# A change to a kernel

A Trainium2 kernel in raw Bass. Each change is traced through the code before it is run; then its result is given, and at the end why.

## The inputs

From the reference program:

~~~python
kernel_name = 'mk_gps_d1_gnn_r8_85d112'
~~~

The reference program's inputs, by name, type and shape:

~~~text
x: float32 [1250, 1024]
src: int32 [40000]
dst: int32 [40000]
L0_gnn_rms_w: float32 [1024]
L0_gnn_W_down: float32 [1024, 256]
L0_gnn_Wl: float32 [256, 256]
L0_gnn_Wr: float32 [256, 256]
L0_gnn_att: float32 [4, 64]
L0_gnn_W_up: float32 [256, 1024]
L0_mix_Wq: float32 [1024, 1024]
L0_mix_bq: float32 [1024]
L0_mix_Wk: float32 [1024, 1024]
L0_mix_bk: float32 [1024]
L0_mix_Wv: float32 [1024, 1024]
L0_mix_bv: float32 [1024]
L0_mix_Wo: float32 [1024, 1024]
L0_mix_bo: float32 [1024]
L0_ffn_gate_w: float32 [512, 1024]
L0_ffn_up_w: float32 [512, 1024]
L0_ffn_down_w: float32 [1024, 512]
L0_ffn_s_in: float32 [1]
L0_ffn_s_in_down: float32 [1]
~~~

## The kernel

This version passes the check below. Parts that the changes do not touch are left out, as marked.

~~~python
from contextlib import ExitStack
import concourse.bass as bass
from concourse import mybir
ALU = mybir.AluOpType
ACT = mybir.ActivationFunctionType
AX = mybir.AxisListType
F32 = mybir.dt.float32
I32 = mybir.dt.int32
BF16 = mybir.dt.bfloat16
F32R = mybir.dt.float32r
ds = bass.ds
N, D = 1250, 1024
E = 40000
HID, HEADS = 256, 4
DH = HID // HEADS
FF = 512
P = 128
# ... lines 18 to 23 stand in the diff
GP = 4
NPAIR = -(-(NT + NC - 1) // GP) * GP
NG = NPAIR // GP
PB = 3
XW = HID + HEADS
PANELS = D // P
TILES = [(0, 417), (417, 417), (834, 416)]
SLOTS = 5
# ... lines 32 to 34 left out
PAD_DST = 4000.0
# ... lines 36 to 38 left out
assert NC * C == N and NJ * PERJ + 1 == NG and NPAIR <= PB * P
class Tensors:
    pass
class Steps:
    def __init__(self, eng, sem):
        self.eng, self.sem, self.base, self.n = eng, sem, 0, 0
    def mark(self, ins):
        self.n += 1
        ins.then_inc(self.sem, 1)
        return self.base + self.n
    def wait(self, value=None):
        self.eng.wait_ge(self.sem, self.base + self.n if value is None else value)
    def do(self, ins):
        self.mark(ins)
        self.wait()
def allocate(nc, ctx):
    k = Tensors()
    def sb(name, shape, dt=F32):
        return ctx.enter_context(nc.sbuf_tensor(name, shape, dt))
    k.src_list = nc.dram_tensor("src_list", (ROWS, TE), I32, kind="Internal").ap()
    k.dst_list = nc.dram_tensor("dst_list", (ROWS, TE), I32, kind="Internal").ap()
    k.xl_rows = nc.dram_tensor("xl_rows", (N, XW), F32, kind="Internal").ap()
    k.local_rows = nc.dram_tensor("local_rows", (PB * P, TE), BF16, kind="Internal").ap()
    k.chunk_list = nc.dram_tensor("chunk_list", (PB, P), I32, kind="Internal").ap()
    k.xn_t = sb("xn_t", [P, KC, N])
# ... lines 64 to 66 left out
    parts = k.parts = sb("parts", [P, NC * 2 * HID])
    k.xr_parts = parts[0:C, :].bitcast(F32R).rearrange("p (c s w) -> p c s w", c=NC, s=2)
    k.sums = parts[:, 0:PB * P * EXTW].rearrange("p (i w) -> p i w", w=EXTW)
    k.xl_keep = sb("xl_keep", [C, NC, XW])
    k.self_score = sb("self_score", [C, NC, HEADS])
    k.src_idx = sb("src_idx", [P, PB * P], I32)
    k.dst_local = sb("dst_local", [P, PB * P])
    k.key_t = sb("key_t", [P, PB, TE])
    k.chunk_row = sb("chunk_row", [1, PB * P], I32)
    k.score = sb("score", [P, PB * P, HEADS])
# ... lines 77 to 83 left out
    k.w_tile = k.score[:, :, :].rearrange("p (a i) h -> p a (i h)", a=3)
    k.work = parts[:, PB * P * EXTW:PB * P * EXTW + 3 * 512].rearrange("p (a i) -> p a i", a=3)
    return k
def allocate_late(nc, ctx, k):
# ... lines 88 to 93 left out
    k.gnn_t = sb("gnn_t", [P, 2, N])
def prepare(nc, a, k):
    xn_t, big, ident, ident_b, xr_parts, xl_keep = k.xn_t, k.big, k.ident, k.ident_b, k.xr_parts, k.xl_keep
    self_score, src_idx, dst_local, key_t, chunk_row, att_b = k.self_score, k.src_idx, k.dst_local, k.key_t, k.chunk_row, k.att_b
    kv, bias_qkv, part_iota, src_list, dst_list, xl_rows = k.kv, k.bias_qkv, k.part_iota, k.src_list, k.dst_list, k.xl_rows
    local_rows, chunk_list, x_all = k.local_rows, k.chunk_list, k.x_all
    with ExitStack() as ctx:
        def S(name, shape, dt=F32):
            return ctx.enter_context(nc.sbuf_tensor(name, shape, dt))
        def ps(name, shape, dt=F32, ctx=ctx):
            return ctx.enter_context(nc.psum_tensor(name, shape, dt))
        def sem(name, ctx=ctx):
            return ctx.enter_context(nc.semaphore(name))
        wd = S("wd", [P, KC, HID])
        wlr = S("wlr", [P, 2, 2 * HID])
        rms_col = S("rms_col", [P, KC])
        ones = S("ones", [P, P])
        stats = S("stats", [C, NC, 2, 6])
        mean_var = S("mean_var", [C, NC, 2])
        sm = S("sm", [C, 8, NC])
        rstd = S("rstd", [C, NC])
        rn = S("rn", [C, NC])
        xd = S("xd", [C, HID])
        xd_t = S("xd_t", [P, 2, C])
        xr = S("xr", [C, 2, HID])
        prod = S("prod", [C, HID])
        att06 = S("att06", [P, HID])
# ... lines 121 to 129 stand in the diff
        chunk_of = S("chunk_of", [P, PB])
        chunk_125 = S("chunk_125", [P, PB])
        cmp9 = S("cmp9", [P, NC - 1])
        nine = S("nine", [P, NC - 1])
        tile_of = S("tile_of", [P, PB])
        tile_i = S("tile_i", [P, PB], I32)
        chunk_i = S("chunk_i", [P, PB], I32)
        rows_d = S("rows_d", [P, PB, TE], I32)
        rows_s = S("rows_s", [P, PB, TE], I32)
        rows_df = S("rows_df", [P, PB, TE])
        rows_sf = S("rows_sf", [P, PB, TE])
        local_t = S("local_t", [P, PB, TE])
        local_b = S("local_b", [P, PB, TE], BF16)
        valid = S("valid", [P, PB, TE])
        pad_i = S("pad_i", [1, 2, 512], I32)
        ps_t = ps("ps_t", [P, 2, 2, 512], ctx=ctx)
        ps_d = ps("ps_d", [P, 512], ctx=ctx)
# ... lines 147 to 152 stand in the diff
        s_list = sem("s_list", ctx)
        s_pad = sem("s_pad", ctx)
        s_dsti = sem("s_dsti", ctx)
        s_v = sem("s_v", ctx)
        s_a = sem("s_a", ctx)
        s_g = sem("s_g", ctx)
        s_sq = sem("s_sq", ctx)
        s_root = sem("s_root", ctx)
# ... lines 161 to 175 left out
        s_cnt = sem("s_cnt", ctx)
        s_cntp = sem("s_cntp", ctx)
        s_tile = sem("s_tile", ctx)
        s_rows = sem("s_rows", ctx)
        s_local = sem("s_local", ctx)
        s_lt = sem("s_lt", ctx)
        s_lst = sem("s_lst", ctx)
        s_crow = sem("s_crow", ctx)
# ... lines 184 to 190 stand in the diff
                sp.dma_start(wlr[:, :, 0:HID], a["L0_gnn_Wl"].rearrange("(k p) n -> p k n", p=P)).then_inc(s_w, 16)
                sp.dma_start(wlr[:, :, HID:], a["L0_gnn_Wr"].rearrange("(k p) n -> p k n", p=P)).then_inc(s_w, 16)
                sp.dma_start(rms_col[:, :], a["L0_gnn_rms_w"].rearrange("(k p) -> p k", p=P), allow_slow_non_contiguous=True).then_inc(s_w, 16)
# ... lines 194 to 206 stand in the diff
                sp.dma_start(chunk_row[:, :], chunk_list.rearrange("(a b) p -> a (b p)", a=1)).then_inc(s_crow, 16)
                sp.wait_ge(s_local, 1)
                sp.dma_start(local_rows.rearrange("(b p) t -> p b t", b=PB), local_b[:, :, :]).then_inc(s_crow, 16)
                for c in range(NC):
                    sp.wait_ge(s_rowx, c + 1)
                    sp.dma_start(xl_rows[C * c:C * c + C, :], xl_keep[:, c, :]).then_inc(s_store[c % 2], 16)
                sp.wait_ge(s_crow, 48)
                sp.wait_ge(s_list, 64)
                for i in range(2):
                    sp.wait_ge(s_store[i], 16 * (NC // 2))
# ... lines 217 to 224 stand in the diff
                nc.gpsimd.tensor_copy(ident_b[:, :], ident[:, :]).then_inc(s_const, 1)
                nc.gpsimd.memset(ones[:, :], 1.0).then_inc(s_const, 1)
                nc.gpsimd.iota(pair_iota[:, :], pattern=[[P, PB]], base=0, channel_multiplier=1,
                               allow_small_or_imprecise_dtypes=True).then_inc(s_const, 1)
                nc.gpsimd.iota(part_iota[:, :], pattern=[[1, 1]], base=0, channel_multiplier=1,
                               allow_small_or_imprecise_dtypes=True).then_inc(s_const, 1)
                nc.gpsimd.iota(nine[:, :], pattern=[[1, NC - 1]], base=1, channel_multiplier=0,
                               allow_small_or_imprecise_dtypes=True).then_inc(s_const, 1)
                nc.gpsimd.memset(kv[:, :, :], 0.0).then_inc(s_const, 1)
                pool.wait_ge(s_tile, 1)
                pool.wait_ge(s_list, 64)
                for b in range(PB):
                    for rows, lst in ((rows_d, dst_list), (rows_s, src_list)):
                        nc.gpsimd.indirect_dma_start(
                            out=rows[:, b, :], out_offset=None, in_=lst,
                            in_offset=bass.IndirectOffsetOnAxis(ap=tile_i[:, b:b + 1], axis=0)).then_inc(s_rows, 16)
                for c in range(NC):
                    pool.wait_ge(s_hi, c + 1)
                    nc.gpsimd.tensor_tensor(xr_parts[:, c, 1, :], xr[:, c % 2, :], xr_parts[:, c, 0, :].bitcast(F32),
                                            ALU.subtract).then_inc(s_parts, 1)
# ... lines 245 to 251 stand in the diff
                    if c >= 2:
                        pe.wait_ge(s_xt, c - 1)
                    for kk in range(KC):
                        t = pe.transpose(ps_t[:, c % 2, kk // 4, (kk % 4) * C:(kk % 4) * C + C],
                                         x_all[:, c, kk * P:(kk + 1) * P], ident[0:C, 0:C])
                    t.then_inc(s_tr, 1)
                transposes(0)
                for c in range(NC):
# ... lines 260 to 267 left out
                    for kk in range(KC):
                        t = pe.matmul(ps_d[0:C, 0:HID], xn_t[:, kk, C * c:C * c + C], wd[:, kk, :],
# ... lines 270 to 274 left out
                    for kk in range(2):
                        t = pe.transpose(ps_s[:, kk * C:(kk + 1) * C], xd[:, kk * P:(kk + 1) * P], ident[0:C, 0:C])
# ... lines 277 to 285 left out
                for i, t3 in enumerate((rows_sf, local_t)):
                    for b in range(PB):
                        t = pe.transpose(ps_t[:, i, 0, b * P:(b + 1) * P], t3[:, b, :], ident[:, :])
                t.then_inc(s_lt, 1)
            @block.scalar
            def _(act):
# ... lines 292 to 294 left out
                for c in range(NC):
                    act.wait_ge(s_tr, c + 1)
                    for h in range(2):
                        t = act.activation(xn_t[:, 4 * h:4 * h + 4, C * c:C * c + C],
                                           ps_t[:, c % 2, h, 0:4 * C].rearrange("p (k n) -> p k n", k=4), ACT.Copy)
# ... lines 300 to 305 left out
                    act.activation(xd[:, :], ps_d[0:C, 0:HID], ACT.Copy, scale=rn[:, c:c + 1]).then_inc(s_xd, 1)
# ... lines 307 to 309 left out
                    act.activation(xd_t[:, :, :], ps_s[:, 0:2 * C].rearrange("p (k n) -> p k n", k=2), ACT.Copy).then_inc(s_xdts, 1)
                    act.wait_ge(s_lr, c + 1)
                    if c >= 2:
                        act.wait_ge(s_rowx, c - 1)
                        act.wait_ge(s_parts, c - 1)
                    act.activation(xl_keep[:, c, 0:HID], ps_lr[0:C, 0:HID], ACT.Copy)
                    act.activation(xr[:, c % 2, :], ps_lr[0:C, HID:], ACT.Copy).then_inc(s_xlr, 1)
                    act.wait_ge(s_xlr, c + 1)
                    act.activation(xr_parts[:, c, 0, :], xr[:, c % 2, :], ACT.Copy).then_inc(s_hi, 1)
# ... lines 319 to 330 stand in the diff
                for kk in range(KC):
                    v.tensor_scalar(wd[:, kk, :], wd[:, kk, :], rms_col[:, kk:kk + 1], None, ALU.mult).then_inc(s_wd, 1)
                v.wait_ge(s_cntp, 1)
                v.wait_ge(s_const, 6)
                q.do(v.tensor_scalar(bounds[:, 0, :], ps_c[:, 0:NC - 1], 1.0 / TE, 63.5 / TE, ALU.mult, ALU.subtract))
                q.do(v.tensor_scalar(bounds[:, 1, :], bounds[:, 0, :], 12582912.0, 12582912.0, ALU.add, ALU.subtract))
                q.do(v.tensor_scalar(bounds[:, 0, :], bounds[:, 1, :], float(NT - 1), None, ALU.min))
                q.do(v.tensor_tensor(bounds[:, 1, :], bounds[:, 0, :], nine[:, :], ALU.add))
                for b in range(PB):
                    q.do(v.tensor_scalar(cmp9[:, :], bounds[:, 1, :], pair_iota[:, b:b + 1], None, ALU.is_le, ALU.add,
                                         accum_out=chunk_of[:, b:b + 1]))
                q.do(v.tensor_tensor(tile_of[:, :], pair_iota[:, :], chunk_of[:, :], ALU.subtract))
                q.do(v.tensor_scalar(tile_i[:, :], tile_of[:, :], float(ROWS - 1), None, ALU.min))
                v.sem_inc(s_tile, 1)
                q.do(v.tensor_copy(chunk_i[:, :], chunk_of[:, :]))
                v.sem_inc(s_tile, 1)
                q.do(v.tensor_scalar(chunk_125[:, :], chunk_of[:, :], float(C), None, ALU.mult))
                for c in range(NC):
                    v.wait_ge(s_x, 16 * NC)
                    for h in range(2):
                        q.mark(v.bn_stats(stats[:, c, h, :], x_all[:, c, h * 512:(h + 1) * 512]))
                q.wait()
                for c in range(NC):
                    q.mark(v.bn_aggr(mean_var[:, c, :], stats[:, c, :, :].rearrange("p a b -> p (a b)")))
                q.wait()
                def inv_root(i, dst):
                    v.sem_inc(s_sq, 1)
# ... lines 358 to 361 left out
                    q.do(v.tensor_scalar(sm[:, 7, :], sm[:, 6, :], -0.5, 1.5, ALU.mult, ALU.add))
                    q.do(v.tensor_tensor(dst, sm[:, 4, :], sm[:, 7, :], ALU.mult))
                q.do(v.tensor_scalar(sm[:, 0, :], mean_var[:, :, 1], 1e-5, None, ALU.add))
# ... lines 365 to 367 left out
                q.do(v.tensor_scalar(sm[:, 2, :], sm[:, 6, :], 1e-6, None, ALU.add))
                for c in range(2):
                    v.tensor_scalar(x_all[:, c, :], x_all[:, c, :], mean_var[:, c, 0:1], rstd[:, c:c + 1],
                                    ALU.subtract, ALU.mult).then_inc(s_norm, 1)
                inv_root(1, rn[:, :])
                v.sem_inc(s_rn, 1)
                for c in range(2, NC):
                    v.tensor_scalar(x_all[:, c, :], x_all[:, c, :], mean_var[:, c, 0:1], rstd[:, c:c + 1],
                                    ALU.subtract, ALU.mult).then_inc(s_norm, 1)
                v.wait_ge(s_rows, 16 * 6)
                q.mark(v.tensor_copy(rows_sf[:, :, :], rows_s[:, :, :]))
                q.do(v.tensor_copy(rows_df[:, :, :], rows_d[:, :, :]))
                for b in range(PB):
                    q.mark(v.tensor_scalar(local_t[:, b, :], rows_df[:, b, :], chunk_125[:, b:b + 1], None, ALU.subtract))
                q.wait()
                q.do(v.tensor_copy(local_b[:, :, :], local_t[:, :, :]))
                v.sem_inc(s_local, 2)
                q.do(v.tensor_scalar(valid[:, :, :], local_t[:, :, :], 0.0, None, ALU.is_ge))
                q.do(v.scalar_tensor_tensor(out=valid[:, :, :], in0=local_t[:, :, :], scalar=float(C), in1=valid[:, :, :],
                                            op0=ALU.is_lt, op1=ALU.mult))
                q.do(v.scalar_tensor_tensor(out=key_t[:, :, :], in0=rows_df[:, :, :], scalar=1.0, in1=valid[:, :, :],
                                            op0=ALU.add, op1=ALU.mult))
                for c in range(NC):
# ... lines 391 to 396 left out
                    v.sem_inc(s_rowx, 1)
# ... lines 398 to 407 left out
def score(nc, a, k):
# ... lines 409 to 416 left out
    BATCH = [(0, 4), (4, 4), (8, 2)]
    with ExitStack() as ctx:
# ... lines 419 to 422 left out
        def sem(name):
            return ctx.enter_context(nc.semaphore("score_" + name))
# ... lines 425 to 441 left out
        ps_t = ps("ps_t", [P, 512])
# ... lines 443 to 464 left out
        with nc.Block() as block:
            @block.sync
            def _(sp):
                def local(g, s, j):
                    sp.wait_ge(s_mt, g + 1)
                    sp.dma_start(local_bc[:, s % 2, :], local_flat[:, ds(g * (GP * TE), GP * TE)].to_broadcast([C, GP * TE])
                                 ).then_inc(s_loc[s % 2], 16)
                with sp.Fori(0, NJ) as j:
                    for s in range(PERJ):
                        local(j * PERJ + s, s, j)
                        if s == 0:
                            sp.wait_ge(s_mix, 6 * j + 3)
                            sp.dma_start(wk[:, :, :], wk_dram[:, :, ds(j * P, P)]).then_inc(s_wk, 16)
                        if s == 3:
                            sp.wait_ge(s_mix, 6 * j + 6)
                            sp.dma_start(wv[:, :, :], wv_dram[:, :, ds(j * P, P)]).then_inc(s_wv, 16)
                        if s == 5:
                            sp.wait_ge(s_wm, j + 1)
                            for i in range(3):
                                sp.dma_start(w_tile[:, i, :], w_rows[i][ds(j * P, P), :]).then_inc(s_wt, 16)
                for s in range(2):
                    local(NG - 1 + s, s, NJ)
            @block.gpsimd
            def _(pool):
                nc.gpsimd.memset(v_t[:, :], 0.0).then_inc(s_init, 1)
                nc.gpsimd.memset(k_rows[:, :, :], 0.0).then_inc(s_init, 1)
                def indices(j, half):
                    nc.gpsimd.tensor_copy(idx_now[:, half, :], src_idx[:, ds((2 * j + half) * (SLOTS * GP), SLOTS * GP)]
                                          ).then_inc(s_idx, 1)
                def gather(g, s, j):
                    pool.wait_ge(s_sc, g + 1)
                    pool.nop().then_inc(s_tick, 1)
                    if s == 4:
                        indices(j, 1)
                    if s == 9:
                        indices(j + 1, 0)
                    if s in (0, 5):
                        pool.wait_ge(s_idx, 2 * j + s // SLOTS + 1)
                        pool.nop().then_inc(s_tick, 1)
                    for q in range(GP):
                        nc.gpsimd.indirect_dma_start(
                            out=gath[:, s % SLOTS, q, :], out_offset=None, in_=xl_rows,
                            in_offset=bass.IndirectOffsetOnAxis(
                                ap=idx_now[:, s // SLOTS, (s % SLOTS) * GP + q:(s % SLOTS) * GP + q + 1], axis=0)
                        ).then_inc(s_gath[s % SLOTS], 16)
                indices(0, 0)
                with pool.Fori(0, NJ) as j:
                    for s in range(PERJ):
                        gather(j * PERJ + s, s, j)
                gather(NG - 1, 0, NJ)
            @block.tensor
            def _(pe):
                pe.sem_inc(s_xr, 2)
                pe.sem_inc(s_mix, 6)
                pe.sem_inc(s_t, 1)
# ... lines 520 to 533 left out
                def panel_slice(j, w, s, first_use, g):
                    cs = None
                    for m in range(MS * s, min(MS * s + MS, 3 * KC)):
                        tile, kk = m // KC, m % KC
                        use = first_use + tile
                        lo, width = TILES[tile]
# ... lines 540 to 548 left out
                def rows_of(j, i, src, batch):
                    lo, count = BATCH[batch]
# ... lines 551 to 588 left out
            def _(act):
                act.sem_inc(s_mfree, 2)
                act.sem_inc(s_vt, 1)
                act.sem_inc(s_tfree, 1)
# ... lines 593 to 596 left out
                def k_tile(j, tile):
                    width = TILES[tile][1]
                    act.wait_ge(s_mix, 6 * j + 7 + tile)
                    act.wait_ge(s_phi, 3 * j + tile + 1)
                    act.nop().then_inc(s_tick, 1)
                    act.activation(k_exp[:, 0:width], ps_m[:, tile % 2, 0:width], ACT.Exp, bias=bias_qkv[:, 1, ds(j, 1)])
                    act.activation(k_relu[:, 0:width], ps_m[:, tile % 2, 0:width], ACT.Relu,
                                   bias=bias_qkv[:, 1, ds(j, 1)]).then_inc(s_ke, 1)
                    act.wait_ge(s_ke, 3 * j + tile + 1)
                    act.sem_inc(s_mfree, 1)
                def v_tile(j, tile):
                    lo, width = TILES[tile]
                    act.wait_ge(s_mix, 6 * j + 10 + tile)
                    act.nop().then_inc(s_tick, 1)
                    act.activation(v_t[:, lo:lo + width], ps_m[:, (3 + tile) % 2, 0:width], ACT.Identity,
                                   bias=bias_qkv[:, 2, ds(j, 1)]).then_inc(s_vt, 1)
                    act.wait_ge(s_vt, 3 * j + tile + 2)
                    act.sem_inc(s_mfree, 1)
                def rows_copy(j, i, dst, batch):
                    lo, count = BATCH[batch]
# ... lines 617 to 619 left out
                def kv_copy(j):
                    act.wait_ge(s_t, 7 * j + 5)
                    act.nop().then_inc(s_tick, 1)
                    act.activation(kv[0:64, ds(j, 1), 0:64], ps_t[0:64, 0:64].unsqueeze(1), ACT.Copy)
                    act.activation(kv[64:P, ds(j, 1), 64:P], ps_t[64:P, 64:P].unsqueeze(1), ACT.Copy).then_inc(s_tfree, 1)
# ... lines 625 to 642 left out
            def _(v):
                v.sem_inc(s_mt, 2)
                v.sem_inc(s_z, 2)
                v.sem_inc(s_sc, 5)
                v.sem_inc(s_phi, 1)
                v.sem_inc(s_wm, 1)
                own = Steps(v, s_v)
                def mask(g, s, j):
                    v.wait_ge(s_loc[s % 2], 16 * (5 * j + s // 2 + 1))
                    v.wait_ge(s_xr, g + 1)
                    v.tensor_scalar(mask_t[:, s % 2, :], local_bc[:, s % 2, :], k.part_iota[0:C, :], None,
                                    ALU.is_equal).then_inc(s_mt, 1)
                def add(g, s, j):
# ... lines 656 to 659 left out
                    v.tensor_tensor(zb[:, u, :].rearrange("p (q d) -> p q d", q=GP), gath[:, s % SLOTS, :, 0:HID],
                                    ps_x[:, u, :, :].rearrange("p h (q d) -> p (h q) d", q=2), ALU.add).then_inc(s_z, 1)
                def reduce(g, s):
# ... lines 663 to 666 left out
                    v.tensor_tensor(k.score[:, ds(g * GP, GP), :], e16[:, :].rearrange("p (q h) -> p q h", q=GP),
                                    gath[:, s % SLOTS, :, HID:XW], ALU.add).then_inc(s_sc, 1)
                def phi(j, tile):
                    lo, width = TILES[tile]
# ... lines 671 to 673 left out
                    v.scalar_tensor_tensor(out=k_t[:, lo:lo + width], in0=k_exp[:, 0:width], scalar=1.0,
                                           in1=k_relu[:, 0:width], op0=ALU.min, op1=ALU.add).then_inc(s_phi, 1)
# ... lines 676 to 695 left out
def maxima(nc, a, k):
    key = k.key_t
    with ExitStack() as ctx:
# ... lines 699 to 702 left out
        def sem(name):
            return ctx.enter_context(nc.semaphore("max_" + name))
# ... lines 705 to 711 left out
        ends = sb("ends", [P, PB, 4, HEADS])
        rows = sb("rows", [HEADS, 4, PB * P])
        on = sb("on", [HEADS, 3, PB * P])
# ... lines 715 to 723 left out
        s_pad = sem("s_pad")
# ... lines 725 to 732 left out
        flat = lambda t: t.rearrange("p a b -> p (a b)")
        with nc.Block() as block:
            @block.gpsimd
            def _(pool):
                nc.gpsimd.memset(k.score[:, NPAIR:, :], 0.0).then_inc(s_pad, 1)
            @block.tensor
            def _(pe):
                pe.wait_ge(s_pad, 1)
                for b in range(PB):
                    for h in range(HEADS):
                        t = pe.transpose(ps_a[:, b, h * TE:(h + 1) * TE], k.score[:, b * P:(b + 1) * P, h], k.ident[:, :])
                t.then_inc(s_tr, 1)
                pe.wait_ge(s_ends, 1)
                for b in range(PB):
                    for i in range(4):
                        t = pe.transpose(ps_r[0:HEADS, i, b * P:(b + 1) * P], ends[:, b, i, :], k.ident[:, :])
                t.then_inc(s_tr, 1)
                pe.wait_ge(s_on, 1)
                for i in range(3):
                    for b in range(PB):
                        t = pe.transpose(ps_l[:, (i * PB + b) * HEADS:(i * PB + b + 1) * HEADS],
                                         on[:, i, b * P:(b + 1) * P], k.ident[0:HEADS, 0:HEADS])
                t.then_inc(s_tr, 1)
                pe.wait_ge(s_m, 1)
                for b in range(PB):
                    for h in range(HEADS):
                        lo = (b * HEADS + h) * TE
                        pe.transpose(ps_a[:, b, h * TE:(h + 1) * TE], top[:, lo:lo + TE], k.ident[:, :])
                    t = pe.transpose(ps_r[:, 0, b * P:(b + 1) * P], last_t[:, b, :], k.ident[:, :])
                t.then_inc(s_tr, 1)
            @block.scalar
            def _(act):
                act.wait_ge(s_tr, 1)
                act.activation(flat(peak_t[:, :, :]), flat(ps_a[:, :, :]), ACT.Copy).then_inc(s_cp, 1)
                act.wait_ge(s_tr, 2)
                act.activation(rows[:, :, :], ps_r[0:HEADS, :, 0:PB * P], ACT.Copy).then_inc(s_cp, 1)
                act.wait_ge(s_tr, 3)
                act.activation(back[:, :, :, :].rearrange("p a b c -> p (a b c)"), ps_l[:, 0:3 * PB * HEADS], ACT.Copy).then_inc(s_cp, 1)
                act.wait_ge(s_tr, 4)
                act.activation(last[:, :], ps_r[:, 0, 0:PB * P], ACT.Copy).then_inc(s_cp, 1)
                act.wait_ge(s_diff, 1)
                act.activation(k.sums[:, :, 0:HEADS], diff[:, :, :], ACT.Exp).then_inc(s_exp, 1)
                act.wait_ge(s_exp, 1)
            @block.vector
            def _(v):
# ... lines 778 to 791 left out
                q.wait()
# ... lines 793 to 803 left out
                q.wait()
                v.sem_inc(s_ends, 1)
# ... lines 806 to 823 left out
                v.sem_inc(s_on, 1)
                v.wait_ge(s_cp, 3)
                for i in range(2):
# ... lines 827 to 831 left out
                    q.wait()
# ... lines 833 to 835 left out
                v.sem_inc(s_m, 1)
# ... lines 837 to 843 left out
                q.wait()
                v.sem_inc(s_diff, 1)
# ... lines 846 to 855 left out
        q.do(v.tensor_reduce(amax, blocks(x), AX.X, ALU.max, apply_absolute_value=True))
# ... lines 857 to 880 left out
def aggregate(nc, a, k, s_late):
# ... lines 882 to 887 left out
    with ExitStack() as ctx:
# ... lines 889 to 892 left out
        def sem(name):
            return ctx.enter_context(nc.semaphore("agg_" + name))
# ... lines 895 to 937 left out
        with nc.Block() as block:
            @block.sync
            def _(sp):
                with sp.Fori(0, NJ) as j:
                    sp.wait_ge(s_mix, 8 * j + 4)
                    sp.dma_start(wq[:, :, :], wq_dram[:, :, ds(j * P, P)]).then_inc(s_wq, 16)
                    sp.wait_ge(s_xq, 3 * j + 3)
                    for i in range(3):
                        sp.dma_start(k.w_tile[:, i, :], w_rows[i][ds(j * P, P), :]).then_inc(s_wt, 16)
                sp.wait_ge(s_mix, 8 * NJ + 8)
                sp.dma_start(k.wo[:, :, :], a["L0_mix_Wo"].rearrange("(k p) o -> p k o", p=P)).then_inc(s_late, 16)
            @block.gpsimd
            def _(pool):
                nc.gpsimd.iota(node_iota[:, :], pattern=[[1, C]], base=0, channel_multiplier=0,
                               allow_small_or_imprecise_dtypes=True).then_inc(s_const, 1)
                nc.gpsimd.memset(zeros, 0.0).then_inc(s_const, 1)
                pool.wait_ge(s_wm, 1)
                nc.gpsimd.partition_all_reduce(k.w_scale[:, 0, :], k.w_scale[:, 1, :], P,
                                               bass.bass_isa.ReduceOp.max).then_inc(s_all, 1)
# ... lines 957 to 959 left out
                def gather(g, s, j):
                    pool.wait_ge(s_agg, g + 1)
                    pool.nop().then_inc(s_tick, 1)
# ... lines 963 to 966 left out
                    if s in (0, 5):
                        pool.wait_ge(s_idx, 2 * j + s // SLOTS + 1)
                        pool.nop().then_inc(s_tick, 1)
                    for q in range(GP):
                        nc.gpsimd.indirect_dma_start(
                            out=gath[:, s % SLOTS, q, :], out_offset=None, in_=k.xl_rows,
                            in_offset=bass.IndirectOffsetOnAxis(
# ... lines 974 to 989 left out
            def _(pe):
                pe.sem_inc(s_agg, SLOTS)
                pe.sem_inc(s_mix, 8)
# ... lines 993 to 1012 left out
                def attention(j, tile):
                    lo, width = TILES[tile]
# ... lines 1015 to 1018 left out
                def panel_slice(j, s):
                    cs = None
                    for m in range(MS * s, min(MS * s + MS, 3 * KC)):
                        tile, kk = m // KC, m % KC
                        lo, width = TILES[tile]
# ... lines 1024 to 1035 left out
                def weights_t(j, use, tiles):
                    pe.wait_ge(s_mfree, 8 * j + use + 1)
                    pe.wait_ge(s_xq, 3 * j + 3 + tiles[-1] + 1)
                    bank = ps_m[:, use % 2, :].bitcast(BF16).rearrange("p (b f) -> p b f", f=P)
# ... lines 1040 to 1072 left out
            def _(act):
                act.sem_inc(s_mfree, 2)
                def q_tile(j, tile):
                    lo, width = TILES[tile]
# ... lines 1077 to 1079 left out
                    act.nop().then_inc(s_tick, 1)
                    act.activation(q_exp[:, 0:width], ps_m[:, use % 2, 0:width], ACT.Exp, bias=k.bias_qkv[:, 0, ds(j, 1)])
                    act.activation(q_t[:, lo:lo + width], ps_m[:, use % 2, 0:width], ACT.Relu,
                                   bias=k.bias_qkv[:, 0, ds(j, 1)]).then_inc(s_qe, 1)
                    act.wait_ge(s_qe, 3 * j + tile + 1)
                    act.sem_inc(s_mfree, 1)
                def attention_copy(j, tile):
                    lo, width = TILES[tile]
                    use = A_USE[tile]
                    act.wait_ge(s_mix, 8 * j + 9 + use)
                    act.nop().then_inc(s_tick, 1)
                    act.activation(attn_t[:, ds(j * N + lo, width)], ps_m[:, use % 2, 0:width], ACT.Copy
                                   ).then_inc(s_mfree, 1)
                def weights_copy(j, use):
                    act.wait_ge(s_mix, 8 * j + 9 + use)
                    act.nop().then_inc(s_tick, 1)
                    bank = ps_m[:, use % 2, :].bitcast(BF16)
# ... lines 1097 to 1108 left out
                with act.Fori(0, NJ) as j:
                    act.wait_ge(s_mix, 8 * j + 7)
                    act.nop().then_inc(s_tick, 1)
                    act.activation(kv_now[:, :].unsqueeze(1), k.kv[:, ds(j + 1, 1), :], ACT.Copy).then_inc(s_kvn, 1)
# ... lines 1113 to 1128 left out
            def _(v):
                v.sem_inc(s_phi, 1)
                v.sem_inc(s_xq, 3)
                own = Steps(v, s_v)
                own.do(v.tensor_reduce(k.w_scale[:, 1, :], k.w_max[:, :, :].rearrange("p j i -> p i j"), AX.X, ALU.max))
                v.sem_inc(s_wm, 1)
# ... lines 1135 to 1141 left out
                def weigh(g, s, j):
# ... lines 1143 to 1148 left out
                    for q in range(GP):
                        v.tensor_scalar(hot[:, slot, q, :], node_iota[:, :], k.dst_local[:, ds(g * GP + q, 1)], None,
                                        ALU.is_equal).then_inc(s_ready, 1)
                def phi(j, tile):
                    lo, width = TILES[tile]
                    v.wait_ge(s_qe, 3 * j + tile + 1)
                    v.scalar_tensor_tensor(out=q_t[:, lo:lo + width], in0=q_exp[:, 0:width], scalar=1.0,
                                           in1=q_t[:, lo:lo + width], op0=ALU.min, op1=ALU.add).then_inc(s_phi, 1)
                start = own.n
                with v.Fori(0, NJ) as j:
                    own.base, own.n = j * (3 * Quantiser.STEPS) + start, 0
                    for s in range(PERJ):
# ... lines 1161 to 1168 left out
                        if s in (2, 5, 8):
# ... lines 1170 to 1173 left out
                            v.sem_inc(s_xq, 1)
# ... lines 1175 to 1185 left out
                v.sem_inc(s_den, 1)
# ... lines 1187 to 1193 left out
                v.sem_inc(s_own, 1)
                for c in range(NC):
# ... lines 1196 to 1202 left out
                    v.tensor_tensor(gnn[:, u, :], gnn[:, u, :], own_part[:, u, :], ALU.add).then_inc(s_gnn, 1)
def finish(nc, a, k, out, s_late):
    attn_t, gnn_t, ident_b = k.big, k.gnn_t, k.ident_b
    with ExitStack() as ctx:
# ... lines 1207 to 1210 left out
        def sem(name):
            return ctx.enter_context(nc.semaphore("fin_" + name))
# ... lines 1213 to 1258 left out
        with nc.Block() as block:
            @block.sync
            def _(sp):
                def load(c):
                    sp.dma_start(x_in[:, c % 2, :], a["x"][C * c:C * c + C, :]).then_inc(s_x[c % 2], 16)
                load(0)
                sp.dma_start(bo[:, :], a["L0_mix_bo"].rearrange("(a f) -> a f", a=1).to_broadcast([C, D])).then_inc(s_w, 16)
                sp.dma_start(w_up[:, :, :], a["L0_gnn_W_up"].rearrange("(k p) o -> p k o", p=P)).then_inc(s_w, 16)
                for i, name in enumerate(("L0_ffn_s_in", "L0_ffn_s_in_down")):
                    sp.dma_start(fs[:, i:i + 1], a[name].rearrange("(a f) -> a f", a=1).to_broadcast([P, 1])).then_inc(s_w, 16)
                load(1)
                for c in range(NC):
                    if c + 2 < NC:
                        sp.wait_ge(s_xb, c + 1)
                        load(c + 2)
                    if c >= 2:
                        sp.wait_ge(s_out, c - 1)
                        sp.dma_start(out[C * (c - 2):C * (c - 1), :], y[:, c % 2, :]).then_inc(s_st[c % 2], 16)
                for c in (NC - 2, NC - 1):
                    sp.wait_ge(s_out, c + 1)
                    sp.dma_start(out[C * c:C * (c + 1), :], y[:, c % 2, :]).then_inc(s_st[c % 2], 16)
                for i in range(2):
                    sp.wait_ge(s_st[i], 16 * (NC // 2))
            @block.gpsimd
            def _(pool):
                pool.wait_ge(s_w, 64)
                for c in range(NC + 2):
                    if c < NC:
                        pool.wait_ge(s_x[c % 2], 16 * (c // 2 + 1))
                        if c >= 2:
                            pool.wait_ge(s_x1, c - 1)
                        nc.gpsimd.tensor_tensor(x_bo[:, c % 2, :], x_in[:, c % 2, :], bo[:, :], ALU.add).then_inc(s_xb, 1)
                    if c >= 2:
                        b = c - 2
                        pool.wait_ge(s_t, b + 1)
                        nc.gpsimd.tensor_tensor(y[:, b % 2, :], y[:, b % 2, :], x1[:, b % 3, :], ALU.add).then_inc(s_out, 1)
            @block.tensor
            def _(pe):
# ... lines 1297 to 1344 left out
            def _(act):
                for c in range(NC + 2):
                    if c < NC:
                        act.wait_ge(s_sq, c + 1)
                        act.activation(root[:, 1:2], root[:, 0:1], ACT.Sqrt).then_inc(s_root, 1)
                    if 1 <= c <= NC:
                        b = c - 1
                        act.wait_ge(s_tx, b + 1)
                        if b:
                            act.wait_ge(s_g, b)
                        act.activation(xq_t[:, :, :], ps_tx[:, :, 0:C], ACT.Copy).then_inc(s_xqt, 1)
                        act.wait_ge(s_g, b + 1)
                        if b:
                            act.wait_ge(s_hid, b)
                        act.activation(e[:, :], ps_g[0:C, 0, :], ACT.Silu, scale=fs[0:C, 5:6]).then_inc(s_e, 1)
                    if c >= 2:
                        b = c - 2
                        act.wait_ge(s_th, b + 1)
                        if b:
                            act.wait_ge(s_dn, b)
                        act.activation(hq_t[:, :, :], ps_th[:, 0:FF // P, 0:C], ACT.Copy).then_inc(s_hqt, 1)
                        act.wait_ge(s_dn, b + 1)
                        if b >= 2:
                            act.wait_ge(s_st[b % 2], 16 * (b // 2))
                        act.activation(y[:, b % 2, :], ps_dn[0:C, :, :].rearrange("p a b -> p (a b)"), ACT.Copy,
                                       scale=fs[0:C, 7:8]).then_inc(s_t, 1)
            @block.vector
            def _(v):
# ... lines 1373 to 1379 left out
                for c in range(NC + 1):
                    if c < NC:
# ... lines 1382 to 1391 left out
                        own.wait()
                        own.do(v.bn_aggr(mv[:, :], stats[:, :, :].rearrange("p a b -> p (a b)")))
                        own.do(v.tensor_scalar(root[:, 0:1], mv[:, 1:2], 1e-5, None, ALU.add))
                        v.sem_inc(s_sq, 1)
# ... lines 1396 to 1406 left out
                        v.sem_inc(s_xq, 1)
                    if c >= 1:
# ... lines 1409 to 1412 left out
                        v.sem_inc(s_hid, 1)
# ... lines 1414 to 1417 left out
                        v.sem_inc(s_hq, 1)
# ... lines 1419 to 1442 left out
~~~

## The check

Each version is built for the chip and then run in the instruction-level simulator with its race detector on. The run must end, and the outputs must be finite and agree with the reference within bounds. A version can fail by a data race, a semaphore race, a deadlock, NaN or inf, wrong values, a read of memory that it has not written, or a refusal by the build. The simulator fills memory that was never written with NaN and refuses most reads of bytes that still belong to an earlier tile.

## Change 1, to the kernel above

~~~diff
--- before.py
+++ after.py
@@ -18,6 +18,7 @@
 KC = D // P
 C = 125
 NC = N // C
+EC = E // C
 TE = 128
 NT = -(-E // TE)
 ROWS = NT + 3
@@ -121,9 +122,26 @@
         att_raw = S("att_raw", [P, HID])
         zsum = S("zsum", [C, HID])
         zred = S("zred", [C, HEADS])
-        dst_i = S("dst_i", [C, E // C], I32)
-        dst_f = S("dst_f", [C, E // C])
-        scratch = S("scratch", [C, E // C])
+        o = Tensors()
+        o.dst_i = S("dst_i", [C, EC], I32)
+        o.src_i = S("src_i", [C, EC], I32)
+        o.next_i = S("next_i", [C, EC], I32)
+        o.dst_f = S("dst_f", [C, EC])
+        o.next_f = S("next_f", [C, EC])
+        o.bad = S("bad", [C, 1])
+        o.unsorted = S("unsorted", [P, 1], I32)
+        o.pos_i = S("pos_i", [C, EC], I32)
+        o.pos_now = S("pos_now", [C, 1], I32)
+        o.val_now = S("val_now", [C, 2], I32)
+        o.node_row = k.score[0:C, :, :].rearrange("p i h -> p (i h)")[:, 0:N]
+        o.pos_f = k.key_t[0:C, :, :].rearrange("p a b -> p (a b)")[:, 0:EC]
+        o.count = k.parts[0:C, 0:N]
+        o.base = k.parts[0:C, N:2 * N]
+        o.first = k.parts[0:C, 2 * N:3 * N]
+        o.hit = k.parts[0:C, 3 * N:4 * N]
+        o.before = S("before", [C, C])
+        o.one_c = S("one_c", [C, P])
+        scratch = S("scratch", [C, EC])
         counts = S("counts", [C, NC - 1])
         bounds = S("bounds", [P, 2, NC - 1])
         pair_iota = S("pair_iota", [P, PB])
@@ -147,6 +165,20 @@
         ps_s = ps("ps_s", [P, 512], ctx=ctx)
         ps_lr = ps("ps_lr", [P, 512], ctx=ctx)
         ps_c = ps("ps_c", [P, 512], ctx=ctx)
+        banks = [ps_t[0:C, 0, 0, :], ps_t[0:C, 0, 1, :], ps_t[0:C, 1, 0, :], ps_t[0:C, 1, 1, :], ps_d[0:C, :], ps_s[0:C, :]]
+        o_ps = banks[0:3], banks[3:6]
+        s_src = sem("s_src", ctx)
+        s_ocon = sem("s_ocon", ctx)
+        s_bad = sem("s_bad", ctx)
+        s_sum = sem("s_sum", ctx)
+        s_flag = sem("s_flag", ctx)
+        s_hist = sem("s_hist", ctx)
+        s_base = sem("s_base", ctx)
+        s_pos = sem("s_pos", ctx)
+        s_now = sem("s_now", ctx)
+        s_scat = sem("s_scat", ctx)
+        s_ov = sem("s_ov", ctx)
+        s_tick0 = sem("s_tick0", ctx)
         s_w = sem("s_w", ctx)
         s_x = sem("s_x", ctx)
         s_const = sem("s_const", ctx)
@@ -184,7 +216,15 @@
         with nc.Block() as block:
             @block.sync
             def _(sp):
-                sp.dma_start(dst_i[:, :], a["dst"].rearrange("(p t) -> p t", p=C)).then_inc(s_dsti, 16)
+                dst1 = a["dst"].rearrange("(a e) -> a e", a=1)
+                sp.dma_start(o.dst_i[:, :], a["dst"].rearrange("(p t) -> p t", p=C)).then_inc(s_dsti, 16)
+                sp.dma_start(o.next_i[0:C - 1, :], a["dst"][1:E - EC + 1].rearrange("(p t) -> p t", t=EC)).then_inc(s_dsti, 16)
+                sp.dma_start(o.next_i[C - 1:C, 0:EC - 1], dst1[:, E - EC + 1:E]).then_inc(s_dsti, 16)
+                sp.dma_start(o.next_i[C - 1:C, EC - 1:EC], dst1[:, E - 1:E]).then_inc(s_dsti, 16)
+                sp.dma_start(o.src_i[:, :], a["src"].rearrange("(p t) -> p t", p=C)).then_inc(s_src, 16)
+                for lst, name in ((src_list, "src"), (dst_list, "dst")):
+                    flat = lst.rearrange("r t -> (r t)")
+                    sp.dma_start(flat[0:E].rearrange("(p t) -> p t", p=C), a[name].rearrange("(p t) -> p t", p=C)).then_inc(s_list, 16)
                 for c in range(NC):
                     sp.dma_start(x_all[:, c, :], a["x"][C * c:C * c + C, :]).then_inc(s_x, 16)
                 sp.dma_start(wd[:, :, :], a["L0_gnn_W_down"].rearrange("(k p) n -> p k n", p=P)).then_inc(s_w, 16)
@@ -194,13 +234,99 @@
                 sp.dma_start(att_raw[:, :], a["L0_gnn_att"].rearrange("(a h) d -> a (h d)", a=1).to_broadcast([P, HID])).then_inc(s_w, 16)
                 for i, name in enumerate(("L0_mix_bq", "L0_mix_bk", "L0_mix_bv")):
                     sp.dma_start(bias_qkv[:, i, :], a[name].rearrange("(k p) -> p k", p=P), allow_slow_non_contiguous=True).then_inc(s_w, 16)
-                for lst, name in ((src_list, "src"), (dst_list, "dst")):
-                    flat = lst.rearrange("r t -> (r t)")
-                    sp.dma_start(flat[0:E].rearrange("(p t) -> p t", p=C), a[name].rearrange("(p t) -> p t", p=C)).then_inc(s_list, 16)
                 sp.wait_ge(s_pad, 2)
                 for i, lst in enumerate((src_list, dst_list)):
                     flat = lst.rearrange("(a r) t -> a (r t)", a=1)
                     sp.dma_start(flat[:, E:ROWS * TE], pad_i[:, i, 0:ROWS * TE - E]).then_inc(s_list, 16)
+            @block.gpsimd
+            def _(pool):
+                g = Steps(pool, s_now)
+                nc.gpsimd.memset(pad_i[:, 0, :], 0).then_inc(s_pad, 1)
+                nc.gpsimd.memset(pad_i[:, 1, :], int(PAD_DST)).then_inc(s_pad, 1)
+                nc.gpsimd.memset(o.one_c[:, :], 1.0).then_inc(s_ocon, 1)
+                pool.wait_ge(s_flag, 1)
+                with pool.If(pool.value_load(o.unsorted[0:1, 0:1]) > 0):
+                    nc.gpsimd.iota(o.node_row, pattern=[[1, N]], base=0, channel_multiplier=0,
+                                   allow_small_or_imprecise_dtypes=True).then_inc(s_ocon, 1)
+                    nc.gpsimd.memset(o.before[:, :], 1.0).then_inc(s_ocon, 1)
+                    pool.wait_ge(s_ocon, 3)
+                    nc.gpsimd.affine_select(out=o.before[:, :], in_=o.before[:, :], compare_op=ALU.is_gt, fill=0.0, base=0,
+                                            pattern=[[1, C]], channel_multiplier=-1).then_inc(s_ocon, 1)
+                    pool.wait_ge(s_pos, 1)
+                    pool.wait_ge(s_src, 16)
+                    pool.wait_ge(s_list, 64)
+                    with pool.Fori(0, EC) as t:
+                        g.base, g.n = 3 * t, 0
+                        g.mark(nc.gpsimd.tensor_copy(o.pos_now[:, :], o.pos_i[:, ds(t, 1)]))
+                        g.mark(nc.gpsimd.tensor_copy(o.val_now[:, 0:1], o.src_i[:, ds(t, 1)]))
+                        g.do(nc.gpsimd.tensor_copy(o.val_now[:, 1:2], o.dst_i[:, ds(t, 1)]))
+                        pool.nop().then_inc(s_tick0, 1)
+                        for i, lst in enumerate((src_list, dst_list)):
+                            nc.gpsimd.indirect_dma_start(
+                                out=lst.rearrange("r (t a) -> (r t) a", a=1),
+                                out_offset=bass.IndirectOffsetOnAxis(ap=o.pos_now[:, 0:1], axis=0),
+                                in_=o.val_now[:, i:i + 1], in_offset=None).then_inc(s_scat, 16)
+                        pool.wait_ge(s_scat, 32 * t + 32)
+            @block.tensor
+            def _(pe):
+                pe.wait_ge(s_ocon, 1)
+                pe.wait_ge(s_bad, 1)
+                pe.matmul(ps_c[:, 0:1], o.one_c[:, :], o.bad[:, :], start=True, stop=True).then_inc(s_sum, 1)
+                pe.wait_ge(s_flag, 1)
+                with pe.If(pe.value_load(o.unsorted[0:1, 0:1]) > 0):
+                    pe.wait_ge(s_ocon, 4)
+                    pe.wait_ge(s_hist, 1)
+                    for bank, lhs in enumerate((o.before, o.one_c)):
+                        for i, (lo, width) in enumerate(TILES):
+                            m = pe.matmul(o_ps[bank][i][:, 0:width], lhs[:, 0:C], o.count[:, lo:lo + width], start=True, stop=True)
+                    m.then_inc(s_base, 1)
+            @block.vector
+            def _(v):
+                q = Steps(v, s_ov)
+                v.wait_ge(s_dsti, 64)
+                q.mark(v.tensor_copy(o.dst_f[:, :], o.dst_i[:, :]))
+                q.do(v.tensor_copy(o.next_f[:, :], o.next_i[:, :]))
+                q.do(v.tensor_tensor(scratch[:, :], o.next_f[:, :], o.dst_f[:, :], ALU.is_lt))
+                v.tensor_reduce(o.bad[:, :], scratch[:, :], AX.X, ALU.add).then_inc(s_bad, 1)
+                v.wait_ge(s_sum, 1)
+                v.wait_ge(s_bad, 1)
+                v.tensor_copy(o.unsorted[:, :], ps_c[:, 0:1]).then_inc(s_flag, 1)
+                for c in range(NC - 1):
+                    q.do(v.tensor_scalar(scratch[:, :], o.dst_f[:, :], float(C * (c + 1)), None, ALU.is_lt, ALU.add,
+                                         accum_out=counts[:, c:c + 1]))
+                v.wait_ge(s_flag, 1)
+                with v.If(v.value_load(o.unsorted[0:1, 0:1]) > 0):
+                    v.wait_ge(s_ocon, 4)
+                    q.do(v.memset(o.count, 0.0))
+                    start = q.n
+                    with v.Fori(0, EC) as t:
+                        q.base, q.n = t + start, 0
+                        q.do(v.scalar_tensor_tensor(out=o.count, in0=o.node_row, scalar=o.dst_f[:, ds(t, 1)], in1=o.count,
+                                                    op0=ALU.is_equal, op1=ALU.add))
+                    q.base, q.n = start + EC, 0
+                    v.sem_inc(s_hist, 1)
+                    v.wait_ge(s_base, 1)
+                    q.do(v.memset(o.hit, 0.0))
+                    for i, (lo, width) in enumerate(TILES):
+                        q.mark(v.tensor_copy(o.base[:, lo:lo + width], o_ps[1][i][:, 0:width]))
+                    q.wait()
+                    q.do(v.tensor_tensor_scan(o.first, o.base, o.hit, 0.0, ALU.add, ALU.add))
+                    q.do(v.tensor_tensor(o.first, o.first, o.base, ALU.subtract))
+                    for i, (lo, width) in enumerate(TILES):
+                        q.mark(v.tensor_tensor(o.base[:, lo:lo + width], o.first[:, lo:lo + width], o_ps[0][i][:, 0:width], ALU.add))
+                    q.wait()
+                    start = q.base + q.n
+                    with v.Fori(0, EC) as t:
+                        q.base, q.n = 3 * t + start, 0
+                        q.do(v.scalar_tensor_tensor(out=o.hit, in0=o.node_row, scalar=o.dst_f[:, ds(t, 1)], in1=o.base,
+                                                    op0=ALU.is_equal, op1=ALU.mult))
+                        q.do(v.tensor_reduce(o.pos_f[:, ds(t, 1)], o.hit, AX.X, ALU.add))
+                        q.do(v.scalar_tensor_tensor(out=o.base, in0=o.node_row, scalar=o.dst_f[:, ds(t, 1)], in1=o.base,
+                                                    op0=ALU.is_equal, op1=ALU.add))
+                    v.tensor_copy(o.pos_i[:, :], o.pos_f).then_inc(s_pos, 1)
+        with nc.Block() as block:
+            @block.sync
+            def _(sp):
                 sp.wait_ge(s_tile, 2)
                 sp.dma_start(chunk_list.rearrange("b p -> p b"), chunk_i[:, :], allow_slow_non_contiguous=True).then_inc(s_crow, 16)
                 sp.wait_ge(s_crow, 16)
@@ -217,8 +343,6 @@
             @block.gpsimd
             def _(pool):
                 g = Steps(pool, s_g)
-                nc.gpsimd.memset(pad_i[:, 0, :], 0).then_inc(s_pad, 1)
-                nc.gpsimd.memset(pad_i[:, 1, :], int(PAD_DST)).then_inc(s_pad, 1)
                 g.do(nc.gpsimd.memset(ident[:, :], 0.0))
                 g.do(nc.gpsimd.affine_select(out=ident[:, :], in_=ident[:, :], compare_op=ALU.not_equal, fill=1.0,
                                              base=0, pattern=[[-1, P]], channel_multiplier=1))
@@ -245,7 +369,6 @@
             @block.tensor
             def _(pe):
                 pe.wait_ge(s_const, 6)
-                pe.wait_ge(s_cnt, 1)
                 pe.matmul(ps_c[:, 0:NC - 1], ones[0:C, :], counts[:, :], start=True, stop=True).then_inc(s_cntp, 1)
                 def transposes(c):
                     pe.wait_ge(s_norm, c + 1)
@@ -319,12 +442,6 @@
             @block.vector
             def _(v):
                 q = Steps(v, s_v)
-                v.wait_ge(s_dsti, 16)
-                q.do(v.tensor_copy(dst_f[:, :], dst_i[:, :]))
-                for c in range(NC - 1):
-                    q.do(v.tensor_scalar(scratch[:, :], dst_f[:, :], float(C * (c + 1)), None, ALU.is_lt, ALU.add,
-                                         accum_out=counts[:, c:c + 1]))
-                v.sem_inc(s_cnt, 1)
                 v.wait_ge(s_w, 16 * 8)
                 v.tensor_scalar(att_b[:, :], att_raw[:, :], (1.0 - SLOPE) / 2, None, ALU.mult)
                 q.do(v.tensor_scalar(att06[:, :], att_raw[:, :], (1.0 + SLOPE) / 2, None, ALU.mult))
~~~

### Trace

1. The diff, hunk by hunk.
 - Constants: `EC = E // C` = 320.
 - Allocation: `dst_i`, `dst_f` move onto `o`. New SBUF tensors are `src_i`, `next_i`, `next_f`, `bad`, `unsorted`, `pos_i`, `pos_now`, `val_now`, `before`, `one_c`. Views lie on `k.score`, `k.key_t`, `k.parts`.
 - PSUM and semaphores: `banks` over `ps_t`, `ps_d`, `ps_s`; twelve new semaphores.
 - Sync: four loads on `s_dsti`, one on `s_src`; the list copies move earlier.
 - A new Block has a sortedness test and a conditional counting sort on Pool, PE and Vector; a second Block holds the old work.
 - Old Block: the pad memsets, `pe.wait_ge(s_cnt, 1)`, the counting and its `sem_inc` go.

2. Shapes. C·EC = 125·320 = 40000 = E. `dst[1:E - EC + 1]` has 39680 = 124·320 elements. The last row takes 319 elements from 39681 to 39999, then `dst[39999]` again. Every byte of `next_i` is written. Four loads give 64, and Vector waits `s_dsti, 64`, the full total.

3. Views. `o.hit` ends at 4·1250 = 5000 of the 5120 words in `parts`. `node_row` needs 1250 of 3·128·4 = 1536 words; `pos_f` needs 320 of 384. All fit.

4. Space. Four tensors of 1280 bytes make 5120; `before` adds 500 and `one_c` 512, plus small columns. Lines that size `big` and the rest are left out, so no total can be formed. PSUM does not grow: `ps_t` holds four banks and the four others bring eight.

5. Sortedness test. `q.mark`, `q.do`, `q.do` bring `s_ov` to 3; the reduction marks `s_bad`. PE waits `s_ocon, 1`, which only the `one_c` memset can meet, since the other increments lie behind `s_flag`. It also waits `s_bad, 1`. The matmul has K=125, M=128, N=1 into one bank. Vector waits `s_sum, 1` and copies to int32 with `s_flag`. Each engine waits `s_flag, 1` before its `value_load`. No cycle exists.

6. Which branch runs? The earlier kernel splits edges into chunks by counting `dst < 125(c+1)` and reads consecutive tiles of the list, so it is right only for a destination-sorted list, and it passes. The printed inputs do not show the order, but a random order would leave edges outside their chunk's tiles. The condition is therefore 0 and the branch is skipped.

7. Branch, for building and counts. Nine counts bring `s_ov` to 12 and memset to 13. The histogram loop waits t+14: 14 first, 174 at t=160, 333 last. Then base 333: memset 334, copies 337, scan 338, subtract 339, adds 342. The second loop runs 343 to 345 first, 823 to 825 at t=160 and 1300 to 1302 last. Pool's `s_now` is 3, then 483 at t=160, then 960; `s_scat` waits 32, 5152, 10240. Both scatter DMAs share `s_scat`, but each trip waits for both. `s_ocon` reaches 3 before the select and 4 after it.

8. Operands in the branch. Pool touches only SBUF; `scalar_tensor_tensor` has its inputs in SBUF starting at partition 0. The add of `o_ps[0]` has one PSUM input. Widths 417 and 416 stay under one bank. A scalar at `ds(t, 1)` resembles `k.dst_local[:, ds(g * GP + q, 1)]`. The Trainium skill does not say whether a register load from PE is restricted.

9. Does PE lose its order behind `counts` when `s_cnt` goes? Each count is followed by a wait on `s_ov`, so the last is complete before Vector leaves the first Block. The passing code has PE in `maxima` read `k.score` after only `s_pad`, although Vector wrote it in an earlier Block. The Block boundary therefore orders compute engines, and this closes. The same boundary puts the `ps_c` read before the second matmul there.

10. Lists. Two copies and two pad writes still make `s_list` 64. The pad writes begin at E and are disjoint from the copies. `s_pad` reaches 2 in the first Block from Pool, and nothing before those memsets blocks. Later readers keep `pool.wait_ge(s_list, 64)`.

11. Who waits for the new load of `src_i`? It is `sp.dma_start(o.src_i[:, :], ...).then_inc(s_src, 16)`. The only wait is `pool.wait_ge(s_src, 16)`, inside the If. When the branch is skipped, no engine ever observes this DMA's completion. Every other load in `prepare` has an unconditional wait: `s_dsti` 64, `s_w` 128, `s_x` 160, `s_list` 64, `s_rows` 96, `s_crow` 48.

12. Could a later DMA on the same issuer stand in for it? The list copies follow it on SP and are awaited through `s_list`. The Trainium skill's DMA page states that completion is not FIFO per issuing engine and that two DMAs through one queue are not ordered in their writes. Under that rule alone, `s_list` at 64 is not shown to prove that `src_i` landed. A strongly ordered increment covers earlier writes from its own SDMA engine, but the engines chosen for each copy depend on shape, and the detector's treatment of this is not visible.

13. Does the Block end cover it? The kernel passes `s_late` from outside to carry the `k.wo` load from `aggregate` into `finish`. That pattern suggests that a Block's end is not relied on to await DMAs.

14. Are the bytes reused? `src_i` belongs to the `prepare` ExitStack. Summing the printed tensors before it (wd 8192, wlr 4096, the others about 11 KiB) puts it roughly 23 KiB above the start of that scope. `score` then allocates `gath`, of 5·4·260·4 = 20800 bytes, `zb` of two 4 KiB slots, and more. Its tensors very likely cover those bytes, and their writers (memsets, gathers, Vector) hold no wait on `s_src`. Unless the strongly ordered increments of step 12 cover the load, that is two writes to the same SBUF with nothing ordering them. The semaphore `s_src` is also released with its 16 increments unobserved, a second form of the same fault.

15. Weighing. The sort logic and counters close, and removal of `s_cnt` is covered by the Block boundary. The riskiest item is the `src_i` load, whose only wait is in a skipped branch. It would show as a data race once `score` writes over that slot, unless the detector credits queue order or a drain at the Block's end. The forecast is a data race, held with moderate confidence.

Verdict before the run: it fails with a data race (chance of passing: 46 in 100).

### Result

The version failed with a semaphore race.

~~~text
SemaphoreRace: The program ends on core 0 but no engine of the core is ordered after these semaphore increments. Wait for each on core 0 before the program ends (a plain Pool drain also waits for Pool's own DMAs):
  semaphore $101 s_src: SP (I-56) (incremented it to 16)
~~~

## Trying a fix

Step 11 found this fault. The message's `s_src`, semaphore $101, which SP (I-56) raised to 16, is the increment of the `o.src_i` load. Pool's wait must move ahead of the If, where both branches meet it; no other printed DMA depends on a conditional wait.

~~~diff
--- before.py
+++ after.py
@@ -245,4 +245,5 @@
                 nc.gpsimd.memset(pad_i[:, 1, :], int(PAD_DST)).then_inc(s_pad, 1)
                 nc.gpsimd.memset(o.one_c[:, :], 1.0).then_inc(s_ocon, 1)
+                pool.wait_ge(s_src, 16)
                 pool.wait_ge(s_flag, 1)
                 with pool.If(pool.value_load(o.unsorted[0:1, 0:1]) > 0):
@@ -254,5 +255,4 @@
                                             pattern=[[1, C]], channel_multiplier=-1).then_inc(s_ocon, 1)
                     pool.wait_ge(s_pos, 1)
-                    pool.wait_ge(s_src, 16)
                     pool.wait_ge(s_list, 64)
                     with pool.Fori(0, EC) as t:
~~~

Pool now waits for all 16 increments of `s_src` on either path, before the first Block ends and before later tensors can reuse the bytes of `o.src_i`. The load is issued without any condition and depends on nothing from Pool, so no deadlock arises. Counts and space stay the same. The remaining risk is a later comparison or a release of space that the reported race hid; the message names only `s_src`, so this weighs little. Chance of passing: 87 in 100.

The patched version passed the check.

The run confirms that an unconditional wait on `s_src` was missing, and no second fault showed; the patched version was not run on a chip. The patch cures the fault. In the branch, Pool's `iota`, `memset` and `affine_select` no longer overlap the load. Pool could instead issue the load inside its If. "no other printed DMA depends on a conditional wait" is false: both `s_scat` scatters do, harmlessly, because they are issued in that same If.

## Why change 1 failed

The deciding rule comes from the message: before the program ends, some engine of the core must be ordered after each such increment. Before the change the load of `dst_i` was covered by `v.wait_ge(s_dsti, 16)` outside any If, and `src_i` did not exist.

On a chip, the DMA skill page makes the full increment the sign that data has landed and denies FIFO completion per issuing engine, and on the skipped path no wait takes the full increment of `s_src` before the bytes of `src_i` are released. The load is issued before the much later scope, so actual harm is improbable; it is not run and remains unclear.

The trace in hindsight. Steps 11 and 12 reached the cause. Step 14 and step 15 then chose the wrong class. Step 14 called the released semaphore "a second form of the same fault", yet step 15 ranked first a race that needs `score` to reuse the bytes. That overlap was only "very likely", from an estimated offset and tensors whose allocation lines are not printed. The unobserved increment needed no address at all: `then_inc(s_src, 16)` against a single conditional wait is certain on the skipped path.

Step 13 offered a pattern as evidence about the Block's end and settled nothing. In step 14, "two writes to the same SBUF with nothing ordering them" was also too strong, since the overlap was not established. The message reports no data race. In the patched version Pool's wait covers the load on both paths before the first Block ends, so the suspected race is closed there as well.

To carry over. When a change starts a DMA unconditionally but waits for it only inside a runtime If, check that on the skipped path too some engine is ordered after the full count before the program ends, and rank that certain unobserved increment above a memory overlap that is merely estimated.
